# A change to a kernel

A Trainium2 kernel in raw Bass. Each change is traced through the code before it is run; then its result is given, and at the end why.

## The inputs

The reference program's inputs, by name, type and shape:

~~~text
x: float32 [2, 512, 128]
ctx_1024: float32 [2, 154, 128]
mask_BxS2_bf1: bool [2, 154]
L0_xattn_gm: float32 [128]
L0_xattn_bm: float32 [128]
L0_xattn_gl: float32 [128]
L0_xattn_bl: float32 [128]
L0_xattn_Wq: float32 [128, 1024]
L0_xattn_Wk: float32 [128, 1024]
L0_xattn_Wv: float32 [128, 1024]
L0_xattn_Wo: float32 [1024, 128]
L0_ffn_gate_w: float32 [16, 128]
L0_ffn_gate_bias: float32 [16]
L0_ffn_w1: float32 [16, 64, 128]
L0_ffn_w2: float32 [16, 128, 64]
L0_ffn_w3: float32 [16, 64, 128]
L0_ffn_ws1: float32 [64, 128]
L0_ffn_ws2: float32 [128, 64]
L0_ffn_ws3: float32 [64, 128]
~~~

## The kernel

This version passes the check below. Parts that the changes do not touch are left out, as marked.

~~~python
from contextlib import ExitStack
import concourse.bass as bass
from concourse import mybir
F32 = mybir.dt.float32
F32R = mybir.dt.float32r
BF16 = mybir.dt.bfloat16
U8 = mybir.dt.uint8
ACT = mybir.ActivationFunctionType
ALU = mybir.AluOpType
AX = mybir.AxisListType
P = 128
B, S, D = 2, 512, 128
CTX = 154
HEADS, DH = 16, 64
PAIRS = HEADS // 2
UNITS = B * PAIRS
SCALE = DH ** -0.5
EPS = 1e-5
QT = S // P
REM = CTX - P
RW = 32
MAIN = P + S
KT = MAIN // P
KEYS = MAIN + RW
HALF = KEYS // 2
C_MAIN, C_LAT, C_REM2 = RW, RW + P, RW + MAIN
KC = C_REM2 + RW
K_AT = 2 * P
C_ALL = C_REM2 + P
E_N, INTER = 16, 64
GROUPS, TOPK_GROUPS, TOPK = 4, 2, 4
GE = E_N // GROUPS
CH = E_N * INTER // P
W13 = (E_N + 1) * INTER
CHUNKS = [(0, c) for c in range(CH + 1)] + [(1, CH)] + [(1, c) for c in range(CH)]
NCH = CH + 1
BIG = 1e30
STU = 1 + 2 * KT
def build(nc, ctx, xt, xT, cx, mask, maskT, lngb, wqkv, wo, gate_w, gate_b, w1, w3, w2, ws2, ident, sel, own, out):
    def sb(name, shape, dt=F32):
        return ctx.enter_context(nc.sbuf_tensor(name, shape, dt))
    def sem(name):
        return ctx.enter_context(nc.semaphore(name))
# ... lines 44 to 50 left out
    lat0 = sb("lat0", [P, B, RW + P])
    kbias = sb("kbias", [P, 2, B])
    idf = sb("idf", [P, P])
    ones = sb("ones", [P, DH])
    eps = sb("eps", [P, 1])
    warm = sb("warm", [P, 1])
    stats = sb("stats", [P, B, 6, 6])
    mv = sb("mv", [P, B, 6, 2])
    sd = sb("sd", [P, B, 6])
    kvT = sb("kvT", [P, B, C_ALL])
    kv_hi = sb("kv_hi", [P, B, KC], F32R)
    kv_lo = sb("kv_lo", [P, B, KC], F32R)
    wq = sb("wq", [P, 3, P])
    wq_hi = sb("wq_hi", [P, 2, P], F32R)
    wq_lo = sb("wq_lo", [P, 2, P], F32R)
    wop = sb("wop", [P, D])
    QA = [sb(f"QA{u}", [P, 2, S], F32R) for u in range(2)]
    QB = [sb(f"QB{u}", [DH + 2, 2, S], F32R) for u in range(2)]
    KA = [sb(f"KA{u}", [P, 2, MAIN + P], F32R) for u in range(2)]
    KB = [sb(f"KB{u}", [DH + 2, 2, MAIN + P], F32R) for u in range(2)]
    V = [sb(f"V{u}", [P, KT, P]) for u in range(2)]
    VR = [sb(f"VR{u}", [P, P]) for u in range(2)]
    nm = sb("nm", [P, QT, 2])
    PR = [sb(f"PR{u}", [P, KT, 2, S]) for u in range(2)]
    own_f = PR[0][:, :, :, :].rearrange("p k h s -> p (k h s)")[:, 0:2 * KEYS].rearrange("p (h n) -> p h n", h=2)
    PRr = [sb(f"PRr{u}", [P, S]) for u in range(2)]
    SUM = [sb(f"SUM{u}", [P, 2, S]) for u in range(2)]
# ... lines 78 to 80 left out
    on = sb("on", [P, S])
# ... lines 82 to 108 left out
    cparts = [sb(f"cparts{b}", [RW + E_N, S], F32R) for b in range(B)]
    sil = [sb(f"sil{u}", [P, S]) for u in range(2)]
    hT = [sb(f"hT{u}", [P, S]) for u in range(3)]
    def pb(name, banks):
        return ctx.enter_context(nc.psum_tensor(name, [P, banks * 512], F32))
    psM = pb("psM", 2)
    psJ = pb("psJ", 2)
    psT = pb("psT", 2)
    psO = pb("psO", 1)
    psX = pb("psX", 1)
    psMJ = [t[:, :].rearrange("p (a n) -> p a n", a=2) for t in (psM, psJ)]
    ld_x, ld_c, ld_s, ld_k, ld_w, ld_f = (sem(n) for n in ("ld_x", "ld_c", "ld_s", "ld_k", "ld_w", "ld_f"))
    ld_qkv, ld_wo, ld_x1, ld_m, ld_mT, ld_sel = (sem(n) for n in ("ld_qkv", "ld_wo", "ld_x1", "ld_m", "ld_mT", "ld_sel"))
    mask_ready, rsd_ready, pool_normed, sel_ready, comb_hi = (
        sem(n) for n in ("mask_ready", "rsd_ready", "pool_normed", "sel_ready", "comb_hi"))
    bias_ready, con_normed = sem("bias_ready"), sem("con_normed")
    kv_high, kv_low, wq_high, wq_low = (sem(n) for n in ("kv_high", "kv_low", "wq_high", "wq_low"))
    ld_w13, w13_high, w13_low, x2_low = (sem(n) for n in ("ld_w13", "w13_high", "w13_low", "x2_low"))
    var_ready, sd_ready, pre_pe, pre_pool = sem("var_ready"), sem("sd_ready"), sem("pre_pe"), sem("pre_pool")
    rows_normed, kv_ready, consts_ready = sem("rows_normed"), sem("kv_ready"), sem("consts_ready")
    k_done, q_done, v_done = sem("k_done"), sem("q_done"), sem("v_done")
    sm_done, mrow_done, st_done, pv_done = sem("sm_done"), sem("mrow_done"), sem("st_done"), sem("pv_done")
    k_own, q_own, k_moved, q_moved, den_turned, den_inv = (
        sem(n) for n in ("k_own", "q_own", "k_moved", "q_moved", "den_turned", "den_inv"))
    den_done, wo_done = sem("den_done"), sem("wo_done")
    rows_out, q_hi, k_hi, v_out, exp_done = (sem(n) for n in ("rows_out", "q_hi", "k_hi", "v_out", "exp_done"))
    q_lo, k_lo, max_done, rden_done, on_done, acc_done = (
        sem(n) for n in ("q_lo", "k_lo", "max_done", "rden_done", "on_done", "acc_done"))
    sum_step, sum_done = sem("sum_step"), sem("sum_done")
    x2_turned, x2_back, gate_logits, comb_turned = (sem(n) for n in ("x2_turned", "x2_back", "gate_logits", "comb_turned"))
    x2_stats, x2_normed, comb_done, parts_done = (sem(n) for n in ("x2_stats", "x2_normed", "comb_done", "parts_done"))
    x2_sd, x2_ready, scores_done = sem("x2_sd"), sem("x2_ready"), sem("scores_done")
    up_done, cb_done, y_done = sem("up_done"), sem("cb_done"), sem("y_done")
    sil_done, h_part, h_done, res_done = sem("sil_done"), sem("h_part"), sem("h_done"), sem("res_done")
    stored = sem("stored")
    def turn_bank(b):
        return psM[:, 0:512] if b == 0 else psX[:, :]
    def sum_bank(b):
        return (psO, psX)[b][:, :]
    def routed(g):
        return g - sum(c == CH for _, c in CHUNKS[:g])
    def back_bank(b):
        return psM[:, 512:1024] if b == 0 else psX[:, :]
    lat = [[(x_tok[:, QT * b + t, :], P, t) for t in range(QT)] for b in range(B)]
    con = [[(c_tok[:, b, 0, :], P, QT), (c_tok[0:REM, b, 1, :], REM, QT + 1)] for b in range(B)]
    block = ctx.enter_context(nc.Block())
    PREP_POOL = 3 + 2 + 2 + 8 + 2 + 1
    TOK = B * QT
    @block.sync
    def _(sp):
        x_tiles = xt.rearrange("(t p) d -> p t d", p=P)
        sp.dma_start(x_tok[:, 0:QT, :], x_tiles[:, 0:QT, :]).then_inc(ld_x, 16)
        sp.dma_start(c_tok[:, :, 0, :], cx[:, 0:P, :].rearrange("b p d -> p b d")).then_inc(ld_c, 16)
        sp.wait_ge(pre_pool, 3)
        sp.dma_start(c_tok[0:REM, :, 1, :], cx[:, P:CTX, :].rearrange("b p d -> p b d")).then_inc(ld_c, 16)
        sp.dma_start(mrow_u8[:, :, :], mask.partition_broadcast(P)).then_inc(ld_m, 16)
        sp.dma_start(own_f[DH:DH + 2, :, :], own.rearrange("(h a) g n -> h a g n", a=2)[:, 0]).then_inc(ld_k, 16)
        sp.dma_start(wq[:, :, :], wqkv[0]).then_inc(ld_qkv, 16)
        sp.dma_start(x_tok[:, QT:TOK, :], x_tiles[:, QT:TOK, :]).then_inc(ld_x1, 16)
        sp.dma_start(mcol_u8[:, 0, :], maskT[0:P, :]).then_inc(ld_mT, 16)
        for h in range(2):
            sp.dma_start(mcol_u8[RW * h:RW * h + REM, 1, :], maskT[P:CTX, :]).then_inc(ld_mT, 16)
        sp.dma_start(w1s[:, :], w1).then_inc(ld_w13, 16)
        sp.dma_start(w3s[:, :], w3).then_inc(ld_w13, 16)
        sp.dma_start(wop[:, :], wo[0]).then_inc(ld_wo, 16)
        sp.dma_start(acc[:, :, :], xT.rearrange("d (b s) -> d b s", b=B)).then_inc(ld_w, 16)
        sp.dma_start(sel_f, sel).then_inc(ld_sel, 16)
        sp.dma_start(gw[:, :], gate_w).then_inc(ld_f, 16)
        sp.dma_start(gbias[:, :], gate_b.partition_broadcast(P)).then_inc(ld_f, 16)
        sp.dma_start(w2s[:, 0:CH, :], w2.rearrange("(c p) d -> p c d", p=P)).then_inc(ld_f, 16)
        sp.dma_start(w2s[0:INTER, CH, :], ws2).then_inc(ld_f, 16)
        def load_qkv(u):
            sp.wait_ge(v_done, u)
            sp.dma_start(wq[:, :, :], wqkv[u % PAIRS]).then_inc(ld_qkv, 16)
        def load_wo(u):
            sp.wait_ge(wo_done, u)
            sp.dma_start(wop[:, :], wo[u % PAIRS]).then_inc(ld_wo, 16)
        def move_parts(u):
            par = u % 2
            for h in range(2):
                cols = slice(RW * h, RW * h + KEYS)
                sp.wait_ge(k_hi, 2 * u + h + 1)
                sp.dma_start(KA[par][DH:P, h, cols].bitcast(F32), KA[par][0:DH, h, cols].bitcast(F32)).then_inc(k_moved, 16)
            sp.wait_ge(q_hi, 2 * u + 2)
            sp.dma_start(QB[par][0:DH, :, :].bitcast(F32), QA[par][0:DH, :, :].bitcast(F32)).then_inc(q_moved, 16)
        load_qkv(1)
        for u in range(UNITS):
            if u + 1 < UNITS:
                move_parts(u + 1)
            if u + 2 < UNITS:
                load_qkv(u + 2)
            if u > 0:
                load_wo(u)
        for b in range(B):
            sp.wait_ge(res_done, b + 1)
            sp.dma_start(out[:, b * S:(b + 1) * S], acc[:, b, :]).then_inc(stored, 16)
        sp.wait_ge(stored, 16 * B)
    @block.gpsimd
    def _(pool):
        nc.gpsimd.memset(eps[:, :], EPS).then_inc(pre_pool, 1)
        nc.gpsimd.memset(c_tok[0:RW, :, 1, :], 0.0).then_inc(pre_pool, 1)
        nc.gpsimd.memset(mcol_u8[:, :, :], 0).then_inc(pre_pool, 1)
        nc.gpsimd.memset(low4[:, :, :], 1.0).then_inc(pre_pool, 1)
        nc.gpsimd.memset(again[:, :, :], 1.0).then_inc(pre_pool, 1)
        for u in range(2):
            nc.gpsimd.memset(VR[u][:, :], 0.0).then_inc(pre_pool, 1)
        for u in range(2):
            for t, rows in ((KA[u], P), (KB[u], DH + 2)):
                nc.gpsimd.memset(t[0:rows, 0, KEYS:].bitcast(F32), 0.0).then_inc(pre_pool, 1)
                nc.gpsimd.memset(t[0:rows, 1, 0:RW].bitcast(F32), 0.0).then_inc(pre_pool, 1)
        for u in range(2):
            nc.gpsimd.memset(cparts[u][:, :].bitcast(F32), 0.0).then_inc(pre_pool, 1)
        nc.gpsimd.memset(kvT[:, :, KC + RW:], 0.0).then_inc(pre_pool, 1)
        pool.wait_ge(pre_pool, PREP_POOL)
        nc.gpsimd.memset(ones[:, :], 1.0).then_inc(pre_pool, 1)
        nc.gpsimd.memset(again[:, :, 0:1], 0.0).then_inc(pre_pool, 1)
        nc.gpsimd.affine_select(out=low4[:, :, :], in_=low4[:, :, :], compare_op=ALU.is_gt, fill=0.0, base=0,
                                pattern=[[1, GROUPS], [-1, GROUPS]], channel_multiplier=0).then_inc(pre_pool, 1)
        pool.wait_ge(ld_m, 16)
        nc.gpsimd.tensor_copy(valid[:, :, RW:], mrow_u8[:, :, 0:P]).then_inc(mask_ready, 1)
        nc.gpsimd.tensor_copy(valid[:, :, 0:REM], mrow_u8[:, :, P:]).then_inc(mask_ready, 1)
        nc.gpsimd.memset(valid[:, :, REM:RW], 0.0).then_inc(mask_ready, 1)
        pool.wait_ge(mask_ready, 3)
        nc.gpsimd.tensor_scalar(lat0[:, :, :], valid[:, :, :], -1.0, 1.0, ALU.mult, ALU.add).then_inc(mask_ready, 1)
        pool.wait_ge(ld_mT, 16 * 3)
        nc.gpsimd.tensor_scalar(kbias[:, :, :], mcol_u8[:, :, :], -1.0, BIG, ALU.add, ALU.mult).then_inc(bias_ready, 1)
        for level in range(2):
            pool.wait_ge(rsd_ready, level + 1)
            for src, rows, k in lat[1]:
                nc.gpsimd.tensor_scalar(src, src, mv[0:rows, 1, k, 0:1], sd[0:rows, 1, k:k + 1],
                                        ALU.subtract, ALU.mult).then_inc(pool_normed, 1)
        def weights_low(u):
            pool.wait_ge(wq_high, u)
            nc.gpsimd.tensor_tensor(wq_lo[:, :, :], wq[:, 0:2, :], wq_hi[:, :, :].bitcast(F32), ALU.subtract)\
                .then_inc(wq_low, 1)
        def inputs_low(b):
            pool.wait_ge(kv_high, b + 1)
            nc.gpsimd.tensor_tensor(kv_lo[:, b, :], kvT[:, b, 0:KC], kv_hi[:, b, :].bitcast(F32), ALU.subtract)\
                .then_inc(kv_low, 1)
        def sums(u, par, split=True):
            step = u * 5
            s, pr, rest = SUM[par], PR[par], PRr[par]
            pool.wait_ge(exp_done, u * STU + 5)
            nc.gpsimd.tensor_tensor(s[:, :, :], pr[:, 0], pr[:, 1], ALU.add).then_inc(sum_step, 1)
            for h in range(2):
                pool.wait_ge(sum_step, step + 1 + h)
                r = slice(RW * h, RW * h + REM)
                nc.gpsimd.tensor_tensor(s[r, h, :], s[r, h, :], rest[r, :], ALU.add).then_inc(sum_step, 1)
            for t in range(2, KT):
                pool.wait_ge(exp_done, u * STU + 3 + 2 * t)
                pool.wait_ge(sum_step, step + 1 + t)
                nc.gpsimd.tensor_tensor(s[:, :, :], s[:, :, :], pr[:, t], ALU.add)\
                    .then_inc(sum_step if t < KT - 1 else sum_done, 1)
                if split and t == 2:
                    weights_low(u + 2)
        inputs_low(0)
        weights_low(1)
        for k, w in enumerate((w1s, w3s)):
            pool.wait_ge(w13_high, k + 1)
            nc.gpsimd.tensor_tensor(w13_lo[:, k, :], w[:, :], w13_hi[:, k, :].bitcast(F32), ALU.subtract)\
                .then_inc(w13_low, 1)
        sums(0, 0)
        inputs_low(1)
        sums(1, 1)
        with pool.Fori(1, PAIRS - 1) as i:
            sums(2 * i, 0)
            sums(2 * i + 1, 1)
        sums(UNITS - 2, 0, split=False)
        sums(UNITS - 1, 1, split=False)
    @block.scalar
    def _(act):
        act.wait_ge(pre_pool, 1)
        nc.scalar.activation(warm[:, :], eps[:, :], ACT.Sqrt)
        act.dma_start(idf[:, :], ident).then_inc(ld_s, 16)
        act.dma_start(gb[:, :], lngb).then_inc(ld_s, 16)
        def deviations(b, k0, k1, count):
            act.wait_ge(var_ready, count)
            nc.scalar.activation(sd[:, b, k0:k1], mv[:, b, k0:k1, 1], ACT.Sqrt, bias=eps[:, 0:1]).then_inc(sd_ready, 1)
        deviations(0, 0, QT, 1)
        deviations(0, QT, QT + 2, 2)
        deviations(0, 0, QT, 3)
        act.wait_ge(ld_s, 32)
        act.wait_ge(ld_k, 16)
        for u in range(2):
            for h in range(2):
                last = nc.scalar.activation(KB[u][DH:DH + 2, h, RW * h:RW * h + KEYS], own_f[DH:DH + 2, h, :], ACT.Copy)
            if u == 0:
                deviations(1, 0, QT + 2, 4)
        last.then_inc(consts_ready, 1)
        def q_high(u, nb):
            act.wait_ge(q_done, u + 1)
            for h in range(2):
                nc.scalar.activation(QA[nb][0:DH, h, :], psM[DH * h:DH * h + DH, 0:S], ACT.Copy).then_inc(q_hi, 1)
        def k_high(u, nb, h):
            if h == 0:
                act.wait_ge(k_done, u + 1)
            dst = KA[nb][0:DH, h, RW * h:RW * h + KEYS]
            src = psJ[DH * h:DH * h + DH, K_AT + (RW if h == 0 else 0):][:, 0:KEYS]
            nc.scalar.activation(dst, src, ACT.Copy).then_inc(k_hi, 1)
        def q_copy(u, nb, h):
            act.wait_ge(q_hi, 2 * u + h + 1)
            nc.scalar.activation(QB[nb][0:DH, h, :], QA[nb][0:DH, h, :].bitcast(F32), ACT.Copy).then_inc(q_own, 1)
        def k_copy(u, nb, h):
            act.wait_ge(k_hi, 2 * u + h + 1)
            dst = KA[nb][DH:P, h, RW * h:RW * h + KEYS]
            src = KA[nb][0:DH, h, RW * h:RW * h + KEYS]
            nc.scalar.activation(dst, src.bitcast(F32), ACT.Copy).then_inc(k_own, 1)
        def v_copy(u, nb, bank):
            act.wait_ge(v_done, u + 1)
            nc.scalar.activation(V[nb][:, :, :].rearrange("p k n -> p (k n)"), bank[:, 0:KT * P], ACT.Copy)
            for h in range(2):
                r = slice(RW * h, RW * h + REM)
                last = nc.scalar.activation(VR[nb][r, DH * h:DH * h + DH],
                                            bank[r, KT * P + DH * h:KT * P + DH * h + DH], ACT.Copy)
            last.then_inc(v_out, 1)
        def exp_tile(u, par, b, n):
            act.wait_ge(st_done, u * STU + n + 1)
            bank = (par * STU + n) % 2
            src = psT[:, bank * 512:bank * 512 + S]
            if n == 0:
                last = nc.scalar.activation(PRr[par][:, :], src, ACT.Exp, bias=kbias[:, 1, b:b + 1],
                                            scale=SCALE)
            elif n <= 2:
                last = nc.scalar.activation(PR[par][:, 0, n - 1, :], src, ACT.Exp, bias=kbias[:, 0, b:b + 1], scale=SCALE)
            else:
                last = nc.scalar.activation(PR[par][:, (n - 1) // 2, (n - 1) % 2, :], src, ACT.Exp, scale=SCALE)
            last.then_inc(exp_done, 1)
        def rows(u, par):
            act.wait_ge(mrow_done, u + 1)
            for h in range(2):
                last = nc.scalar.activation(QB[par][DH:DH + 2, h, :], psX[0:2, :], ACT.Copy)
            last.then_inc(rows_out, 1)
        def unit(u, par, b, split=True):
            other = 1 - par
            rows(u, par)
            q_high(u + 1, other)
            k_high(u + 1, other, 0)
            k_high(u + 1, other, 1)
            exp_tile(u, par, b, 0)
            exp_tile(u, par, b, 1)
            v_copy(u + 1, other, psJ)
            for n in range(2, 6):
                exp_tile(u, par, b, n)
            if split:
                weights_high(u + 2)
            for n in range(6, STU):
                exp_tile(u, par, b, n)
        def token_deviations(b):
            act.wait_ge(x2_stats, b + 1)
            nc.scalar.activation(sd[:, b, 0:QT], mv[:, b, 0:QT, 1], ACT.Sqrt, bias=eps[:, 0:1]).then_inc(x2_sd, 1)
        def tokens_back(b):
            act.wait_ge(x2_back, b + 1)
            nc.scalar.activation(x2_hi[:, b, :], back_bank(b)[:, 0:S], ACT.Copy)
            nc.scalar.activation(x2T[:, b, :], back_bank(b)[:, 0:S], ACT.Copy).then_inc(x2_ready, 1)
        def gate_exp(b):
            act.wait_ge(gate_logits, b + 1)
            nc.scalar.activation(sc[:, :, :].rearrange("p t e -> p (t e)"), turn_bank(b)[:, 0:QT * E_N], ACT.Exp,
                                 scale=-1.0).then_inc(scores_done, 1)
        def comb_high(b):
            act.wait_ge(comb_turned, b + 1)
            nc.scalar.activation(cparts[b][0:E_N, :], back_bank(b)[0:E_N, 0:S], ACT.Copy).then_inc(comb_hi, 1)
        def inputs_high(b):
            act.wait_ge(kv_ready, 2 * b + 2)
            nc.scalar.activation(kv_hi[:, b, :], kvT[:, b, 0:KC], ACT.Copy).then_inc(kv_high, 1)
        def weights_high(u):
            act.wait_ge(ld_qkv, 16 * (u + 1))
            act.wait_ge(k_done, u)
            nc.scalar.activation(wq_hi[:, :, :], wq[:, 0:2, :], ACT.Copy).then_inc(wq_high, 1)
        act.wait_ge(pre_pool, PREP_POOL)
        q_high(0, 0)
        inputs_high(0)
        k_high(0, 0, 0)
        k_high(0, 0, 1)
        k_copy(0, 0, 0)
        k_copy(0, 0, 1)
        deviations(1, 0, QT, 5)
        v_copy(0, 0, psT)
        q_copy(0, 0, 0)
        q_copy(0, 0, 1)
        weights_high(1)
        act.wait_ge(bias_ready, 1)
        nc.scalar.activation(warm[:, :], kbias[:, 0, 0:1], ACT.Exp)
        act.wait_ge(ld_w13, 32)
        for k, w in enumerate((w1s, w3s)):
            nc.scalar.activation(w13_hi[:, k, :], w[:, :], ACT.Copy).then_inc(w13_high, 1)
        unit(0, 0, 0)
        inputs_high(1)
        unit(1, 1, 0)
        unit(2, 0, 0)
        with act.Fori(1, PAIRS // 2 - 1) as i:
            unit(2 * i + 1, 1, 0)
            unit(2 * i + 2, 0, 0)
        unit(PAIRS - 1, 1, 0)
        unit(PAIRS, 0, 1)
        with act.Fori(PAIRS // 2, PAIRS - 2) as i:
            unit(2 * i + 1, 1, 1)
            unit(2 * i + 2, 0, 1)
        unit(UNITS - 3, 1, 1)
        unit(UNITS - 2, 0, 1, split=False)
        rows(UNITS - 1, 1)
        token_deviations(0)
        for n in range(4):
            exp_tile(UNITS - 1, 1, 1, n)
        tokens_back(0)
        exp_tile(UNITS - 1, 1, 1, 4)
        gate_exp(0)
        for n in range(5, STU):
            exp_tile(UNITS - 1, 1, 1, n)
        comb_high(0)
        def silu(g):
            c = CHUNKS[g][1]
            rows = P if c < CH else INTER
            act.wait_ge(up_done, g + 1)
            if g >= 2:
                act.wait_ge(h_done, g - 1)
            nc.scalar.activation(sil[g % 2][0:rows, :], psM[0:rows, (g % 2) * 512:(g % 2) * 512 + S],
                                 ACT.Silu).then_inc(sil_done, 1)
# ... lines 426 to 436 left out
    def _(dve):
        link = [0]
        link_sem = sem("dve_link")
        def linked(ins):
            link[0] += 1
            ins.then_inc(link_sem, 1)
            dve.wait_ge(link_sem, link[0])
        linked(nc.vector.memset(mv[:, :, :, :], 1.0))
        def stats_of(b, tiles):
            for src, rows, k in tiles:
                last = nc.vector.bn_stats(stats[0:rows, b, k, :], src)
            linked(last)
            for src, rows, k in tiles:
                last = nc.vector.bn_aggr(mv[0:rows, b, k, :], stats[0:rows, b, k, :])
            return last
        def deviations_inverted(b, k0, k1, count):
            dve.wait_ge(sd_ready, count)
            return nc.vector.reciprocal(sd[:, b, k0:k1], sd[:, b, k0:k1])
        def centred(b, tiles):
            for src, rows, k in tiles:
                last = nc.vector.tensor_scalar(src, src, mv[0:rows, b, k, 0:1], sd[0:rows, b, k:k + 1],
                                               ALU.subtract, ALU.mult)
            return last
        def latents_turned(b, src):
            nc.vector.tensor_scalar(kvT[:, b, C_LAT:C_LAT + S], src, gb[:, 2:3], gb[:, 3:4], ALU.mult, ALU.add)\
                .then_inc(kv_ready, 1)
        def context_turned(b, src):
            cT = kvT[:, b, 0:C_LAT]
            linked(nc.vector.tensor_scalar(cT, src, gb[:, 0:1], gb[:, 1:2], ALU.mult, ALU.add))
            nc.vector.tensor_scalar(lat0[:, b, :], lat0[:, b, :], kvT[:, b, C_LAT:C_LAT + 1], None, ALU.mult)
            linked(nc.vector.tensor_tensor(cT, cT, valid[:, b, :], ALU.mult))
            linked(nc.vector.tensor_tensor(cT, cT, lat0[:, b, :], ALU.add))
            nc.vector.tensor_copy(kvT[:, b, C_REM2:C_REM2 + 2 * RW].rearrange("p (a n) -> p a n", a=2),
                                  cT[:, 0:RW].unsqueeze(1).broadcast_to([P, 2, RW])).then_inc(kv_ready, 1)
# ... lines 471 to 480 left out
        centred(0, lat[0]).then_inc(rows_normed, 1)
        dve.wait_ge(ld_x1, 16)
        stats_of(1, lat[1] + con[1]).then_inc(var_ready, 1)
        dve.wait_ge(ld_s, 32)
# ... lines 485 to 492 left out
        def q_low(u, nb):
            for h in range(2):
                dve.wait_ge(q_hi, 2 * u + h + 1)
                last = nc.vector.tensor_tensor(QA[nb][DH:P, h, :], psM[DH * h:DH * h + DH, 0:S],
                                               QA[nb][0:DH, h, :].bitcast(F32), ALU.subtract)
            last.then_inc(q_lo, 1)
        def k_low(u, nb):
            for h in range(2):
                dve.wait_ge(k_hi, 2 * u + h + 1)
                cols = slice(RW * h, RW * h + KEYS)
                src = psJ[DH * h:DH * h + DH, K_AT + (RW if h == 0 else 0):][:, 0:KEYS]
                last = nc.vector.tensor_tensor(KB[nb][0:DH, h, cols], src, KA[nb][0:DH, h, cols].bitcast(F32),
                                               ALU.subtract)
            last.then_inc(k_lo, 1)
        def norm_out(u):
            dve.wait_ge(den_done, u + 1)
            nc.vector.transpose(dturn[:, :], psX[:, :]).then_inc(den_turned, 1)
            dve.wait_ge(den_turned, u + 1)
            nc.vector.reciprocal(dinv[:, :], dturn[:, :].rearrange("p (j a) -> p j a", a=32)[:, :, 0]).then_inc(den_inv, 1)
            dve.wait_ge(den_inv, u + 1)
            nc.vector.transpose(rden[:, :].rearrange("p (j a) -> p j a", a=32),
                                dinv[:, :].unsqueeze(2).broadcast_to([P, S // 32, 32])).then_inc(rden_done, 1)
            dve.wait_ge(rden_done, u + 1)
            dve.wait_ge(pv_done, u + 1)
            nc.vector.tensor_tensor(on[:, :], psO[:, :], rden[:, :], ALU.mult).then_inc(on_done, 1)
        def maxima(u, ns):
            for n in ns:
                dve.wait_ge(sm_done, u * 2 * QT + n + 1)
                nc.vector.tensor_reduce(nm[:, n % QT, n // QT:n // QT + 1], psMJ[n % 2][:, :, 0:HALF], AX.XY, ALU.max,
                                        negate=True).then_inc(max_done, 1)
        def add_out(u, b):
            dve.wait_ge(wo_done, u + 1)
            nc.vector.tensor_tensor(acc[:, b, :], acc[:, b, :], psX[:, :], ALU.add).then_inc(acc_done, 1)
        def unit(u, par, pb, prev=True):
            other = 1 - par
            q_low(u + 1, other)
# ... lines 529 to 542 left out
        def token_stats(b):
            dve.wait_ge(x2_turned, b + 1)
            stats_of(b, turned_tiles(b)).then_inc(x2_stats, 1)
        def turned_tiles(b):
            return [(turn_bank(b)[:, P * t:P * t + P], P, t) for t in range(QT)]
        def token_norm(b):
            dve.wait_ge(x2_sd, b + 1)
            linked(nc.vector.reciprocal(sd[:, b, 0:QT], sd[:, b, 0:QT]))
            for src, rows, k in turned_tiles(b):
                last = nc.vector.tensor_scalar(x2n[:, k, :], src, mv[:, b, k, 0:1], sd[:, b, k:k + 1],
                                               ALU.subtract, ALU.mult)
            last.then_inc(x2_normed, 1)
# ... lines 555 to 562 left out
        unit(0, 0, 0, prev=False)
        dve.wait_ge(ld_sel, 16)
        nc.vector.tensor_copy(sel_r[:, :], sel_f).then_inc(sel_ready, 1)
        unit(1, 1, 0)
# ... lines 567 to 612 left out
        def tokens_low(b):
            dve.wait_ge(x2_ready, b + 1)
            nc.vector.tensor_tensor(x2_lo[:, b, :], x2T[:, b, :], x2_hi[:, b, :].bitcast(F32), ALU.subtract)\
                .then_inc(x2_low, 1)
        def parts_low(b):
            dve.wait_ge(comb_hi, b + 1)
            nc.vector.tensor_tensor(cparts[b][RW:RW + E_N, :], back_bank(b)[0:E_N, 0:S],
                                    cparts[b][0:E_N, :].bitcast(F32), ALU.subtract).then_inc(parts_done, 1)
        def hidden(g):
            c = CHUNKS[g][1]
# ... lines 623 to 635 left out
        def result(b):
            dve.wait_ge(y_done, (b + 1) * NCH)
            nc.vector.tensor_tensor(acc[:, b, :], acc[:, b, :], sum_bank(b), ALU.add).then_inc(res_done, 1)
# ... lines 639 to 667 left out
    def _(pe):
        def turn(b):
            for t in range(QT):
                last = nc.tensor.transpose(turn_bank(b)[:, P * t:P * t + P], acc[:, b, P * t:P * t + P], idf[:, :])
            last.then_inc(x2_turned, 1)
        def turn_back(b):
            pe.wait_ge(x2_normed, b + 1)
            for t in range(QT):
                last = nc.tensor.transpose(back_bank(b)[:, P * t:P * t + P], x2n[:, t, :], idf[:, :])
            last.then_inc(x2_back, 1)
        def gate(b):
            pe.wait_ge(ld_f, 16 * 4)
            pe.wait_ge(x2_ready, b + 1)
            for t in range(QT):
                last = nc.tensor.matmul(turn_bank(b)[:, E_N * t:E_N * t + E_N], x2T[:, b, P * t:P * t + P], gw[:, :],
                                        start=True, stop=True)
            last.then_inc(gate_logits, 1)
        def turn_comb(b):
            pe.wait_ge(comb_done, b + 1)
            for t in range(QT):
                last = nc.tensor.transpose(back_bank(b)[0:E_N, P * t:P * t + P], comb[:, t, :], idf[:, :])
            last.then_inc(comb_turned, 1)
        def turn_latents(b, dst):
            for t in range(QT):
                last = nc.tensor.transpose(dst[:, P * t:P * t + P], x_tok[:, QT * b + t, :], idf[:, :])
            last.then_inc(pre_pe, 1)
        def turn_context(b, dst):
            nc.tensor.transpose(dst[:, 0:RW], c_tok[0:RW, b, 1, :], idf[0:RW, 0:RW])
            nc.tensor.transpose(dst[:, RW:RW + P], c_tok[:, b, 0, :], idf[:, :]).then_inc(pre_pe, 1)
        def up(g):
            b, c = CHUNKS[g]
            rows = P if c < CH else INTER
            if g >= 2:
                pe.wait_ge(h_done, g - 1)
            if g % NCH == 0:
                pe.wait_ge(x2_low, b + 1)
                pe.wait_ge(w13_low, 2)
            for k, bank in enumerate((psM, psJ)):
                dst, cols = bank[0:rows, (g % 2) * 512:(g % 2) * 512 + S], slice(P * c, P * c + rows)
                nc.tensor.matmul(dst, w13_hi[:, k, cols], x2_hi[:, b, :], start=True, stop=False)
                nc.tensor.matmul(dst, w13_hi[:, k, cols], x2_lo[:, b, :], start=False, stop=False)
                last = nc.tensor.matmul(dst, w13_lo[:, k, cols], x2_hi[:, b, :], start=False, stop=True)
            last.then_inc(up_done, 1)
        def spread(g):
            b, c = CHUNKS[g]
            if c < CH:
                nc.tensor.matmul(psT[:, (g % 2) * 512:(g % 2) * 512 + S], sel_r[:, P * c:P * c + P], cparts[b][:, :],
                                 start=True, stop=True).then_inc(cb_done, 1)
        def down(g):
            b, c = CHUNKS[g]
            rows = P if c < CH else INTER
            first, last = g % NCH == 0, g % NCH == NCH - 1
            pe.wait_ge(h_done, g + 1)
            if g == 0:
                pe.wait_ge(on_done, UNITS)
            nc.tensor.matmul(sum_bank(b), w2s[0:rows, c, :], hT[g % 3][0:rows, :], start=first, stop=last)\
                .then_inc(y_done, 1)
        def parts_product(dst, k, x_hi, x_lo):
            nc.tensor.matmul(dst, wq_hi[:, k, :], x_hi, start=True, stop=False)
            nc.tensor.matmul(dst, wq_hi[:, k, :], x_lo, start=False, stop=False)
            return nc.tensor.matmul(dst, wq_lo[:, k, :], x_hi, start=False, stop=True)
        K_CUT = [((0, 512 - K_AT), (K_AT, 512)), ((512 - K_AT, KC), (512, K_AT + KC))]
        def project_k(b):
            for (lo, hi), (at, end) in K_CUT:
                last = parts_product(psJ[:, at:end], 1, kv_hi[:, b, lo:hi], kv_lo[:, b, lo:hi])
            last.then_inc(k_done, 1)
        def project_q(b):
            lat_cols = slice(C_LAT, C_LAT + S)
            parts_product(psM[:, 0:S], 0, kv_hi[:, b, lat_cols], kv_lo[:, b, lat_cols]).then_inc(q_done, 1)
        def project_v(u, b, bank):
            for t in range(KT):
                nc.tensor.matmul(bank[:, P * t:P * t + P], kvT[:, b, C_MAIN + P * t:C_MAIN + P * t + P], wq[:, 2, :],
                                 start=True, stop=True)
            nc.tensor.matmul(bank[:, MAIN:MAIN + P], kvT[:, b, C_REM2:C_REM2 + P], wq[:, 2, :],
                             start=True, stop=True).then_inc(v_done, 1)
        def max_scores(u, par, n, first=False):
            h, t = divmod(n, QT)
            if n == 0:
                pe.wait_ge(q_lo, u + 1)
                if first:
                    pe.wait_ge(k_own, 2)
                else:
                    pe.wait_ge(k_moved, 32 * u)
            elif n == 1:
                if first:
                    pe.wait_ge(k_lo, 1)
                else:
                    pe.wait_ge(v_out, u + 1)
            else:
                pe.wait_ge(max_done, u * 2 * QT + n - 1)
            for a in range(2):
                lo = RW * h + HALF * a
                last = nc.tensor.matmul((psM, psJ)[n % 2][:, 512 * a:512 * a + HALF], QA[par][:, h, P * t:P * t + P],
                                        KA[par][:, h, lo:lo + HALF], start=True, stop=True)
            last.then_inc(sm_done, 1)
        def max_rows(u):
            pe.wait_ge(max_done, (u + 1) * 2 * QT)
            for t in range(QT):
                last = nc.tensor.transpose(psX[0:2, P * t:P * t + P], nm[:, t, :], idf[:, :])
            last.then_inc(mrow_done, 1)
        def score_tile(u, par, n, first=False):
            bank = (par * STU + n) % 2
            dst = psT[:, bank * 512:bank * 512 + S]
            if n == 0:
                pe.wait_ge(rows_out, u + 1)
                if first:
                    pe.wait_ge(q_own, 2)
                else:
                    pe.wait_ge(q_moved, 16 * u)
                parts = [(0, MAIN), (1, 0)]
            else:
                if n >= 2:
                    pe.wait_ge(exp_done, u * STU + n - 1)
                h = (n - 1) % 2
                parts = [(h, RW * 2 * h + (n - 1) // 2 * P)]
            for j, (h, lo) in enumerate(parts):
                nc.tensor.matmul(dst, KA[par][:, h, lo:lo + P], QA[par][:, h, :], start=j == 0, stop=False)
                last = nc.tensor.matmul(dst, KB[par][:, h, lo:lo + P], QB[par][:, h, :], start=False, stop=j == len(parts) - 1)
            last.then_inc(st_done, 1)
        def weigh_values(u, par, js, prev=True):
            if js[0] == 0 and prev:
                pe.wait_ge(on_done, u)
            for j in js:
                for h in range(2):
                    cols = slice(DH * h, DH * h + DH)
                    pe.wait_ge(exp_done, u * STU + (1 if j == 0 else 2 * j + h))
                    if j == 0:
                        v, p = VR[par][:, cols], PRr[par][:, :]
                    else:
                        v, p = V[par][:, j - 1, cols], PR[par][:, j - 1, h, :]
                    last = nc.tensor.matmul(psO[cols, :], v, p, start=j == 0, stop=j == KT)
                if j == KT:
                    last.then_inc(pv_done, 1)
        def denominators(u, par, rows):
            pe.wait_ge(rows_out, rows)
            pe.wait_ge(sum_done, u + 1)
            for h in range(2):
                last = nc.tensor.matmul(psX[DH * h:DH * h + DH, :], ones[:, :], SUM[par][:, h, :], start=True, stop=True)
            last.then_inc(den_done, 1)
        def project_out(u):
            pe.wait_ge(on_done, u + 1)
            nc.tensor.matmul(psX[:, :], wop[:, :], on[:, :], start=True, stop=True).then_inc(wo_done, 1)
        ALL_J = range(KT + 1)
        def unit(u, par, nb, prev=True, first=False):
            other = 1 - par
            pe.wait_ge(wq_low, u + 1)
            pe.wait_ge(max_done, u * 2 * QT + 2 * QT - 1)
            project_q(nb)
# ... lines 816 to 819 left out
            if prev:
                weigh_values(u - 1, other, ALL_J, prev=not first)
                denominators(u - 1, other, u + 1)
            score_tile(u, par, 0, first=not prev)
            if not prev:
                pe.wait_ge(pool_normed, 2 * QT)
                turn_latents(1, psX)
            score_tile(u, par, 1)
            pe.wait_ge(k_lo, u + 2)
            project_v(u + 1, nb, psJ)
            max_scores(u + 1, other, 0)
            score_tile(u, par, 2)
            max_scores(u + 1, other, 1)
            score_tile(u, par, 3)
            max_scores(u + 1, other, 2)
            score_tile(u, par, 4)
            max_scores(u + 1, other, 3)
            score_tile(u, par, 5)
            score_tile(u, par, 6)
            max_scores(u + 1, other, 4)
            if prev:
                pe.wait_ge(ld_wo, 16 * u)
                project_out(u - 1)
            else:
                pe.wait_ge(kv_ready, 3)
                pe.wait_ge(con_normed, 1)
                turn_context(1, psX)
            score_tile(u, par, 7)
            max_scores(u + 1, other, 5)
            score_tile(u, par, 8)
            max_scores(u + 1, other, 6)
            score_tile(u, par, 9)
            max_scores(u + 1, other, 7)
            score_tile(u, par, 10)
        def last_unit():
            u, par = UNITS - 1, 1
            pe.wait_ge(max_done, u * 2 * QT + 2 * QT)
            turn(0)
# ... lines 858 to 860 left out
            denominators(u - 1, 0, u + 1)
            score_tile(u, par, 0)
            score_tile(u, par, 1)
            turn_back(0)
            for n in range(2, 6):
                score_tile(u, par, n)
            gate(0)
            score_tile(u, par, 6)
            pe.wait_ge(ld_wo, 16 * u)
            project_out(u - 1)
            for n in range(7, STU):
                score_tile(u, par, n)
            pe.wait_ge(scores_done, 1)
            up(0)
            weigh_values(u, par, ALL_J)
            turn_comb(0)
        pe.wait_ge(ld_s, 16 * 2)
        pe.wait_ge(rows_normed, 1)
        turn_context(0, psT)
        pe.wait_ge(rows_normed, 2)
        turn_latents(0, psM)
        pe.wait_ge(kv_ready, 1)
        pe.wait_ge(ld_qkv, 16)
        nc.tensor.matmul(psM[:, 0:S], wq[:, 0, :], kvT[:, 0, C_LAT:C_LAT + S], start=True, stop=True).then_inc(q_done, 1)
        pe.wait_ge(kv_ready, 2)
        for (lo, hi), (at, end) in K_CUT:
            last = nc.tensor.matmul(psJ[:, at:end], wq[:, 1, :], kvT[:, 0, lo:hi], start=True, stop=True)
        last.then_inc(k_done, 1)
        project_v(0, 0, psT)
        pe.wait_ge(consts_ready, 1)
        for n in range(2 * QT):
            max_scores(0, 0, n, first=True)
        pe.wait_ge(kv_low, 1)
        unit(0, 0, 0, prev=False, first=True)
        unit(1, 1, 0, first=True)
        unit(2, 0, 0)
        with pe.Fori(1, PAIRS // 2 - 1) as i:
            unit(2 * i + 1, 1, 0)
            unit(2 * i + 2, 0, 0)
        pe.wait_ge(kv_ready, 4)
        pe.wait_ge(kv_low, 2)
        unit(PAIRS - 1, 1, 1)
        unit(PAIRS, 0, 1)
        with pe.Fori(PAIRS // 2, PAIRS - 1) as i:
            unit(2 * i + 1, 1, 1)
            unit(2 * i + 2, 0, 1)
# ... lines 907 to 910 left out
        spread(0)
        denominators(UNITS - 1, 1, UNITS)
        spread(1)
        for g in range(2, len(CHUNKS)):
# ... lines 915 to 918 left out
            if g == 3:
                pe.wait_ge(ld_wo, 16 * UNITS)
                project_out(UNITS - 1)
            elif g == 4:
                pe.wait_ge(acc_done, UNITS)
                turn(1)
            elif g == 6:
# ... lines 926 to 933 left out
def kernel(x, ctx_1024, mask_BxS2_bf1, L0_xattn_gm, L0_xattn_bm, L0_xattn_gl, L0_xattn_bl, L0_xattn_Wq, L0_xattn_Wk,
# ... lines 935 to 941 left out
    def by_pair(w):
        return a(w).reshape(D, PAIRS, P)
# ... lines 944 to 970 left out
    aps = [nc.dram_tensor(k, v.shape, mybir.dt.from_np(v.dtype), kind="ExternalInput").ap() for k, v in arrays.items()]
    out = nc.dram_tensor("out_T", (D, B * S), F32, kind="ExternalOutput").ap()
# ... lines 973 to 977 left out
~~~

## The check

Each version is built for the chip and then run in the instruction-level simulator with its race detector on. The run must end, and the outputs must be finite and agree with the reference within bounds. A version can fail by a data race, a semaphore race, a deadlock, NaN or inf, wrong values, a read of memory that it has not written, or a refusal by the build. The simulator fills memory that was never written with NaN and refuses most reads of bytes that still belong to an earlier tile.

## Change 1, to the kernel above

~~~diff
--- before.py
+++ after.py
@@ -60,7 +60,8 @@
     kvT = sb("kvT", [P, B, C_ALL])
     kv_hi = sb("kv_hi", [P, B, KC], F32R)
     kv_lo = sb("kv_lo", [P, B, KC], F32R)
-    wq = sb("wq", [P, 3, P])
+    wqk = sb("wqk", [P, 2, P])
+    wv = sb("wv", [P, P])
     wq_hi = sb("wq_hi", [P, 2, P], F32R)
     wq_lo = sb("wq_lo", [P, 2, P], F32R)
     wop = sb("wop", [P, D])
@@ -118,7 +119,7 @@
     psX = pb("psX", 1)
     psMJ = [t[:, :].rearrange("p (a n) -> p a n", a=2) for t in (psM, psJ)]
     ld_x, ld_c, ld_s, ld_k, ld_w, ld_f = (sem(n) for n in ("ld_x", "ld_c", "ld_s", "ld_k", "ld_w", "ld_f"))
-    ld_qkv, ld_wo, ld_x1, ld_m, ld_mT, ld_sel = (sem(n) for n in ("ld_qkv", "ld_wo", "ld_x1", "ld_m", "ld_mT", "ld_sel"))
+    ld_qk, ld_v, ld_wo, ld_x1, ld_m, ld_mT, ld_sel = (sem(n) for n in ("ld_qk", "ld_v", "ld_wo", "ld_x1", "ld_m", "ld_mT", "ld_sel"))
     mask_ready, rsd_ready, pool_normed, sel_ready, comb_hi = (
         sem(n) for n in ("mask_ready", "rsd_ready", "pool_normed", "sel_ready", "comb_hi"))
     bias_ready, con_normed = sem("bias_ready"), sem("con_normed")
@@ -163,7 +164,8 @@
         sp.dma_start(c_tok[0:REM, :, 1, :], cx[:, P:CTX, :].rearrange("b p d -> p b d")).then_inc(ld_c, 16)
         sp.dma_start(mrow_u8[:, :, :], mask.partition_broadcast(P)).then_inc(ld_m, 16)
         sp.dma_start(own_f[DH:DH + 2, :, :], own.rearrange("(h a) g n -> h a g n", a=2)[:, 0]).then_inc(ld_k, 16)
-        sp.dma_start(wq[:, :, :], wqkv[0]).then_inc(ld_qkv, 16)
+        sp.dma_start(wqk[:, :, :], wqkv[0][:, 0:2, :]).then_inc(ld_qk, 16)
+        sp.dma_start(wv[:, :], wqkv[0][:, 2, :]).then_inc(ld_v, 16)
         sp.dma_start(x_tok[:, QT:TOK, :], x_tiles[:, QT:TOK, :]).then_inc(ld_x1, 16)
         sp.dma_start(mcol_u8[:, 0, :], maskT[0:P, :]).then_inc(ld_mT, 16)
         for h in range(2):
@@ -177,9 +179,15 @@
         sp.dma_start(gbias[:, :], gate_b.partition_broadcast(P)).then_inc(ld_f, 16)
         sp.dma_start(w2s[:, 0:CH, :], w2.rearrange("(c p) d -> p c d", p=P)).then_inc(ld_f, 16)
         sp.dma_start(w2s[0:INTER, CH, :], ws2).then_inc(ld_f, 16)
-        def load_qkv(u):
+        def load_qk(u):
+            if u == 1:
+                sp.wait_ge(k_done, 1)
+            else:
+                sp.wait_ge(wq_low, u - 1)
+            sp.dma_start(wqk[:, :, :], wqkv[u % PAIRS][:, 0:2, :]).then_inc(ld_qk, 16)
+        def load_v(u):
             sp.wait_ge(v_done, u)
-            sp.dma_start(wq[:, :, :], wqkv[u % PAIRS]).then_inc(ld_qkv, 16)
+            sp.dma_start(wv[:, :], wqkv[u % PAIRS][:, 2, :]).then_inc(ld_v, 16)
         def load_wo(u):
             sp.wait_ge(wo_done, u)
             sp.dma_start(wop[:, :], wo[u % PAIRS]).then_inc(ld_wo, 16)
@@ -191,12 +199,15 @@
                 sp.dma_start(KA[par][DH:P, h, cols].bitcast(F32), KA[par][0:DH, h, cols].bitcast(F32)).then_inc(k_moved, 16)
             sp.wait_ge(q_hi, 2 * u + 2)
             sp.dma_start(QB[par][0:DH, :, :].bitcast(F32), QA[par][0:DH, :, :].bitcast(F32)).then_inc(q_moved, 16)
-        load_qkv(1)
+        load_qk(1)
+        load_v(1)
         for u in range(UNITS):
+            if u + 2 < UNITS:
+                load_qk(u + 2)
             if u + 1 < UNITS:
                 move_parts(u + 1)
             if u + 2 < UNITS:
-                load_qkv(u + 2)
+                load_v(u + 2)
             if u > 0:
                 load_wo(u)
         for b in range(B):
@@ -239,7 +250,7 @@
                                         ALU.subtract, ALU.mult).then_inc(pool_normed, 1)
         def weights_low(u):
             pool.wait_ge(wq_high, u)
-            nc.gpsimd.tensor_tensor(wq_lo[:, :, :], wq[:, 0:2, :], wq_hi[:, :, :].bitcast(F32), ALU.subtract)\
+            nc.gpsimd.tensor_tensor(wq_lo[:, :, :], wqk[:, :, :], wq_hi[:, :, :].bitcast(F32), ALU.subtract)\
                 .then_inc(wq_low, 1)
         def inputs_low(b):
             pool.wait_ge(kv_high, b + 1)
@@ -248,6 +259,8 @@
         def sums(u, par, split=True):
             step = u * 5
             s, pr, rest = SUM[par], PR[par], PRr[par]
+            if split:
+                weights_low(u + 2)
             pool.wait_ge(exp_done, u * STU + 5)
             nc.gpsimd.tensor_tensor(s[:, :, :], pr[:, 0], pr[:, 1], ALU.add).then_inc(sum_step, 1)
             for h in range(2):
@@ -259,8 +272,6 @@
                 pool.wait_ge(sum_step, step + 1 + t)
                 nc.gpsimd.tensor_tensor(s[:, :, :], s[:, :, :], pr[:, t], ALU.add)\
                     .then_inc(sum_step if t < KT - 1 else sum_done, 1)
-                if split and t == 2:
-                    weights_low(u + 2)
         inputs_low(0)
         weights_low(1)
         for k, w in enumerate((w1s, w3s)):
@@ -344,13 +355,13 @@
             q_high(u + 1, other)
             k_high(u + 1, other, 0)
             k_high(u + 1, other, 1)
+            if split:
+                weights_high(u + 2)
             exp_tile(u, par, b, 0)
             exp_tile(u, par, b, 1)
             v_copy(u + 1, other, psJ)
             for n in range(2, 6):
                 exp_tile(u, par, b, n)
-            if split:
-                weights_high(u + 2)
             for n in range(6, STU):
                 exp_tile(u, par, b, n)
         def token_deviations(b):
@@ -371,9 +382,9 @@
             act.wait_ge(kv_ready, 2 * b + 2)
             nc.scalar.activation(kv_hi[:, b, :], kvT[:, b, 0:KC], ACT.Copy).then_inc(kv_high, 1)
         def weights_high(u):
-            act.wait_ge(ld_qkv, 16 * (u + 1))
+            act.wait_ge(ld_qk, 16 * (u + 1))
             act.wait_ge(k_done, u)
-            nc.scalar.activation(wq_hi[:, :, :], wq[:, 0:2, :], ACT.Copy).then_inc(wq_high, 1)
+            nc.scalar.activation(wq_hi[:, :, :], wqk[:, :, :], ACT.Copy).then_inc(wq_high, 1)
         act.wait_ge(pre_pool, PREP_POOL)
         q_high(0, 0)
         inputs_high(0)
@@ -735,10 +746,11 @@
             lat_cols = slice(C_LAT, C_LAT + S)
             parts_product(psM[:, 0:S], 0, kv_hi[:, b, lat_cols], kv_lo[:, b, lat_cols]).then_inc(q_done, 1)
         def project_v(u, b, bank):
+            pe.wait_ge(ld_v, 16 * (u + 1))
             for t in range(KT):
-                nc.tensor.matmul(bank[:, P * t:P * t + P], kvT[:, b, C_MAIN + P * t:C_MAIN + P * t + P], wq[:, 2, :],
+                nc.tensor.matmul(bank[:, P * t:P * t + P], kvT[:, b, C_MAIN + P * t:C_MAIN + P * t + P], wv[:, :],
                                  start=True, stop=True)
-            nc.tensor.matmul(bank[:, MAIN:MAIN + P], kvT[:, b, C_REM2:C_REM2 + P], wq[:, 2, :],
+            nc.tensor.matmul(bank[:, MAIN:MAIN + P], kvT[:, b, C_REM2:C_REM2 + P], wv[:, :],
                              start=True, stop=True).then_inc(v_done, 1)
         def max_scores(u, par, n, first=False):
             h, t = divmod(n, QT)
@@ -829,12 +841,12 @@
             project_v(u + 1, nb, psJ)
             max_scores(u + 1, other, 0)
             score_tile(u, par, 2)
+            score_tile(u, par, 3)
             max_scores(u + 1, other, 1)
-            score_tile(u, par, 3)
+            score_tile(u, par, 4)
             max_scores(u + 1, other, 2)
-            score_tile(u, par, 4)
+            score_tile(u, par, 5)
             max_scores(u + 1, other, 3)
-            score_tile(u, par, 5)
             score_tile(u, par, 6)
             max_scores(u + 1, other, 4)
             if prev:
@@ -880,11 +892,11 @@
         pe.wait_ge(rows_normed, 2)
         turn_latents(0, psM)
         pe.wait_ge(kv_ready, 1)
-        pe.wait_ge(ld_qkv, 16)
-        nc.tensor.matmul(psM[:, 0:S], wq[:, 0, :], kvT[:, 0, C_LAT:C_LAT + S], start=True, stop=True).then_inc(q_done, 1)
+        pe.wait_ge(ld_qk, 16)
+        nc.tensor.matmul(psM[:, 0:S], wqk[:, 0, :], kvT[:, 0, C_LAT:C_LAT + S], start=True, stop=True).then_inc(q_done, 1)
         pe.wait_ge(kv_ready, 2)
         for (lo, hi), (at, end) in K_CUT:
-            last = nc.tensor.matmul(psJ[:, at:end], wq[:, 1, :], kvT[:, 0, lo:hi], start=True, stop=True)
+            last = nc.tensor.matmul(psJ[:, at:end], wqk[:, 1, :], kvT[:, 0, lo:hi], start=True, stop=True)
         last.then_inc(k_done, 1)
         project_v(0, 0, psT)
         pe.wait_ge(consts_ready, 1)
~~~

### Trace

1. Hunks in order.
 - `wq [P,3,P]` becomes `wqk [P,2,P]` plus `wv [P,P]`; the bytes per partition are unchanged (1536).
 - `ld_qkv` becomes `ld_qk` and `ld_v`, one semaphore more.
 - SP: the first load is split; `load_qkv` becomes `load_qk` (waits `k_done` 1 or `wq_low` u-1) and `load_v` (waits `v_done` u); `load_qk(u+2)` goes before `move_parts(u+1)`.
 - Pool: `weights_low(u+2)` moves from inside `sums` (t == 2) to its head, and reads `wqk`.
 - ACT: `weights_high(u+2)` moves from after exp tile 5 to before exp tile 0, and waits `ld_qk`.
 - PE: `project_v` waits `ld_v` 16(u+1) and reads `wv`; score tiles 3, 4, 5 move ahead of max_scores 1, 2, 3; the prologue reads `wqk`.

2. Operands. `wqkv[0][:, 0:2, :]` is a [P,2,P] DRAM slice into [P,2,P]; `wqkv[0][:, 2, :]` is [P,P] into [P,P]. The last dimension is contiguous (512 bytes). `wv[:, :]` is a legal fp32 moving operand in place of `wq[:, 2, :]`; `wqk[:, 0, :]` is the same stationary shape as before. The Pool op has three SBUF operands of one shape. Nothing here is refused.

3. First loads of `wqk`. Load 0 gives `ld_qk` 16, and the prologue PE waits for it. `load_qk(1)` waits `k_done >= 1`: the Q and K prologue matmuls read `wqk[0]` and `wqk[1]`; the increment sits on the last K matmul, and matmuls complete in program order. Does anything else read load 0? `weights_high(1)` waits `ld_qk` 32, so it takes load 1. Load 1 is thus safe. `load_v(1)` waits `v_done` 1, which `project_v(0)` raises last.

4. Later loads of `wqk`. `load_qk(2)` waits `wq_low >= 1`. The nth `wq_low` increment is `weights_low(n)`, since `weights_low(1)` comes first, then `sums(0)` calls `weights_low(2)`. So `load_qk(u)` runs after `weights_low(u-1)` has read `wqk`; that op itself waited `wq_high >= u-1`, so ACT's read has also completed. Q and K matmuls for u >= 1 read only `wq_hi`/`wq_lo`. The overwrite is ordered.

5. Write of `wq_hi` by `weights_high(u+2)`. Previous readers are the unit u+1 parts on PE (`project_q`/`project_k` in PE `unit(u)`) and Pool `weights_low(u+1)`. `act.wait_ge(k_done, u+2)` covers PE: `k_done` u+2 is raised by the K projection of unit u+1, after its Q projection. PE's unit began with `wq_low >= u+1`, so Pool's read of the earlier `wq_hi` ended before it. Closed through `k_done`. `k_high(u+1,...,0)` already waited `k_done` u+2, so the new position adds no wait there beyond `ld_qk`.

6. Write of `wq_lo` by `weights_low(u+2)`. It waits `wq_high >= u+2`, which follows `k_done` u+2, so PE has read `wq_lo` for unit u+1. Chain complete.

7. Pool order at the head of `sums(0)`: `weights_low(2)` now waits `wq_high` 2, raised by ACT `unit(0)` after `k_high(1)`. That needs `k_done` 2, from PE `unit(0)`, which needs `wq_low` 1 (done in Pool before) and `max_done` 7. `project_k` is in lines left out (816 to 819) and its place cannot be read, though `k_high` already preceded exp 0. Pool operations preceding: `inputs_low(0)`, `w13_low` after `w13_high`, which ACT issues before `unit(0)`. No circle.
 `inputs_low(1)` follows `sums(0)` and waits `kv_high` 2, issued by ACT after `unit(0)`. Same as before.

8. Can Pool's earlier wait block the sums, or the sums block ACT? Pool `sums(u)` waits `wq_high` u+2; ACT reaches it in `unit(u)` before exp tiles. ACT there waits `ld_qk` 16(u+3). SP `load_qk(u+2)` at loop trip u waits `wq_low` u+1, from Pool `sums(u-1)` head. SP before trip u has passed `move_parts(u)`, `load_v(u+1)` (`v_done` u+1) and `load_wo(u-1)` (`wo_done` u-1).
 With u = 0: SP waits `v_done` 1 in the prologue, then `wq_low` 1: Pool after `weights_low(1)`, needing ACT `weights_high(1)`, needing `ld_qk` 32, already issued. Fine.
 With u = 1: SP finishes trip 0: `move_parts(1)` needs `k_hi` 3, 4 and `q_hi` 4, ACT `unit(0)` before `weights_high(2)`; `load_v(2)` needs `v_done` 2, PE `project_v(1)` in `unit(0)`. Then `load_qk(3)` waits `wq_low` 2. ACT `unit(1)` reaches `weights_high(3)` and waits it; PE's `unit(0)` finishes without ACT beyond exp 10. Fine.
 With u = 2: trip 1 has `load_wo(1)`, waiting `wo_done` 1. `project_out(0)` is in PE `unit(1)`, after `max_scores(2,...,4)`. This needs ACT `unit(1)` exps, which follow `weights_high(3)`, which needs `load_qk(3)`, issued at the head of trip 1. So no circle; `load_qk(4)` comes after `wo_done` 1 in PE `unit(1)`, and ACT needs it in `unit(2)`.

9. In PE `unit(1)`: `project_v(2)` needs `ld_v` 48, from `load_v(2)` in trip 0, which waits `v_done` 2 only. For u general, `project_v(u+1)` needs `load_v(u+1)`, trip u-1, after `move_parts(u)`. Before it lies `load_wo(u-2)` (`wo_done` u-2), from PE `unit(u-1)`. Closed. First trip: `project_v(0)` needs 16, given.

10. PE reorder. `score_tile(3)` needs `exp_done` u*11+2, tile 4 needs +3, tile 5 +4. ACT: exp 0, exp 1, `v_copy(u+1)`, exp 2 onwards. `v_copy` waits `v_done` u+2, raised before `max_scores` 0. Is anything between needed from max_scores? Tile 3 needs exp 1, before `v_copy`. Tile 4 needs exp 2, after `v_copy`, which waits only `v_done`. `max_scores(1)` waits `v_out` u+2, so psJ is read before being overwritten; that holds. Max 2 waits `max_done` of max 0, issued by DVE.

11. DVE order: lines 529 to 542 are left out, so where `maxima` sits against `norm_out` and `add_out` is not seen. Each PE wait for max n is on max n-2, raised by DVE from `sm_done`, and no moved tile depends on DVE. Exp tiles wait only `st_done`. So moving score tiles earlier cannot add a wait on DVE.

12. Banks of psT. Does the moved tile overwrite unread scores? Tile n goes to bank n parity and waits exp n-2, unaffected by the move. psT is also free of max traffic (psM, psJ). `QA`/`KA` for u are not rewritten until unit u+1's ACT. Closed.

13. Is any wait replaced that protected `SUM`? `sums(u)` overwrites `SUM[par]` last read by denominators(u-2); the wait `exp_done` u*11+5 remains immediately before the add. Exp 4 depends on score tile 4, which PE issues after denominators(u-1). Unaffected.
 `PR` and `PRr` are written by exps and read by Pool u-2 and PE weigh u-2; PE denominators(u-1) waits `sum_done` u before `score_tile(0)` of u. With Pool's earlier `weights_low(u+2)` this is after `sum_done` u, and ACT `weights_high(u+2)` does not precede Pool's `sums(u-1)` by dependence: it needs `load_qk(u+2)`, after `wq_low` u+1 at the head of `sums(u-1)`. No circle.

14. Dynamic loops and tails. Pool Fori runs u = 2 to 13, then split=False for 14, 15: `weights_low` reaches 15. ACT split covers u = 0 to 13, then unit 14 without: `weights_high` up to 15. SP `load_qk` up to 15. Counts agree. In `sums` and ACT, u is a register value in the waits only, as `u + 2` was. `u == 1` is only tested on SP's Python integers.

15. Race by semaphore: `ld_qk` load u+2 is issued after `wq_low` u+1, which follows `wq_high` u+1 and its wait for `ld_qk` 16(u+2). Hence loads do not overlap in flight on `ld_qk`, which answers the Trainium skill's warning about two DMAs sharing a count. Is it so for `ld_v`? `load_v(u)` follows `v_done` u, whose `project_v(u-1)` waited `ld_v` 16u. Closed.

16. Forecast: a pass. The riskiest new access is the early reload of `wqk`, closed by `sp.wait_ge(wq_low, u - 1)` with `k_done` covering unit 0. The unseen parts of the PE and DVE units leave a small remainder of doubt about a deadlock.

Verdict before the run: it passes the check (chance of passing: 88 in 100).

### Result

The version failed with a semaphore race.

~~~text
SemaphoreRace: PE (I-2184) waits for semaphore $145 q_moved >= 16, which can be met by SP (I-84) (incremented it to 16) and also by SP (I-94) (incremented it to 32): on hardware the wait may pass after either.
~~~

## Trying a fix

PE's wait is `pe.wait_ge(q_moved, 16 * u)` in `score_tile` for u = 1. It counts the QB copy of `move_parts(1)` (16), but the copy of `move_parts(2)` (32) can also meet it. That copy waits for `q_hi` 6, hence `q_done` 3, which PE's `unit(1)` raises in `project_q`, before this wait. Formerly `load_qkv(2)` followed the first copy on SP's queue; `ld_qkv` 48, `wq_high` 2, `wq_low` 2 and `q_done` 3 carried that order to the second copy. Placing `load_qk(u + 2)` before `move_parts(u + 1)` cut this chain; `ld_v` 48 is awaited only later, in `project_v(2)`. While the copies share `q_moved`, each copy must follow its predecessor's completion. Waiting on SP beside the copy supplies this for every unit and keeps the early load. Between units `k_moved` already has such order, and so do `ld_qk` and `ld_v`.

~~~diff
--- before.py
+++ after.py
@@ -199,4 +199,6 @@
                 sp.dma_start(KA[par][DH:P, h, cols].bitcast(F32), KA[par][0:DH, h, cols].bitcast(F32)).then_inc(k_moved, 16)
             sp.wait_ge(q_hi, 2 * u + 2)
+            if u > 1:
+                sp.wait_ge(q_moved, 16 * (u - 1))
             sp.dma_start(QB[par][0:DH, :, :].bitcast(F32), QA[par][0:DH, :, :].bitcast(F32)).then_inc(q_moved, 16)
         load_qk(1)
~~~

The copy that raises `q_moved` to 16u is now issued only after all 16(u - 1) earlier increments, exactly those that PE's preceding wait counts, so it can no longer race with that wait. `move_parts(1)` has no predecessor and needs no wait. The awaited copy is already issued and depends on nothing later in SP's stream, so no circle arises. A second fault hidden in left-out lines is the main remaining risk. Chance of passing: 88 in 100.

The patched version passed the check.

The run confirms that ordering each QB copy after the previous one's completion removes the race; a chip run was not made. The patch cures it. The same order could come through PE, by an added wait for `q_moved` 16u in PE's `unit` before `project_q(nb)` (not run). `k_moved` has such order only between units: the two copies of one unit are not ordered by completion and need not be, since PE waits for both. Given up: SP's later loads stand behind the new wait.

## Why change 1 failed

A later increment is safe if ordered after the wait or after the increments it counts. Before the change the second held: the Trainium skill's DMA page says an increment lands after that engine's earlier writes. That the checker credits this is likely, not printed.

A chip could be harmed (not run): the same page says two transfers sharing a count can fill it early, leaving part of `QB[1]` stale.

The trace in hindsight. Step 15 had the right rule but applied it only to the two new semaphores, concluding "loads do not overlap in flight on `ld_qk`". It assumed that semaphores whose own lines were untouched kept their ordering. Step 1 had recorded that "`load_qk(u+2)` goes before `move_parts(u+1)`", and no later step asked what the old place of the load had proved about `q_moved`.

Listing the waits that lead from one `q_moved` increment to the next finds none on the first in the failing version; the patched version puts one there. `k_moved` survives, because `max_scores(1, 1, 0)` waits 32 before PE raises `q_done` 3.

Step 9 also slipped, harmlessly: `wo_done` u-2 comes from `project_out(u-3)` in PE `unit(u-2)`, not `unit(u-1)`. Two more slips are as harmless: in step 11, max 0 and max 1 wait for `q_lo`, `k_moved` and `v_out` rather than for an earlier max, and in step 12, tile n of an odd unit goes to the other bank, since `par * STU` is odd there.

To carry over. When a DMA is moved ahead of others on the same queue, check every shared semaphore of the transfers it passed: a wait on its completion may have been what showed the earlier transfer had landed before the next one was issued.
